# A change to a kernel

A Trainium2 kernel in raw Bass. Each change is traced through the code before it is run; then its result is given, and at the end why.

## The inputs

The reference program's inputs, by name, type and shape:

~~~text
x: float32 [8, 64, 256, 256]
L0_conv_gn_w: float32 [64]
L0_conv_gn_b: float32 [64]
L0_conv_gate_w: float32 [64, 64]
L0_conv_gate_b: float32 [64]
L0_conv_upd_w: float32 [64, 64]
L0_conv_upd_b: float32 [64]
L1_conv_norm1_w: float32 [64]
L1_conv_norm1_b: float32 [64]
L1_conv_fgn1_w: float32 [64, 2, 3, 3]
L1_conv_fgn1_b: float32 [64]
L1_conv_fgn2_w: float32 [1152, 64, 1, 1]
L1_conv_fgn2_b: float32 [1152]
L1_conv_norm2_w: float32 [64]
L1_conv_norm2_b: float32 [64]
L1_conv_ffn1_w: float32 [128, 64, 1, 1]
L1_conv_ffn1_b: float32 [128]
L1_conv_ffn2_w: float32 [64, 128, 1, 1]
L1_conv_ffn2_b: float32 [64]
~~~

## The kernel

This version passes the check below. Parts that the changes do not touch are left out, as marked.

~~~python
import numpy as np
import concourse.bass as bass
from concourse import mybir
from contextlib import ExitStack
FP32 = mybir.dt.float32
BF16 = mybir.dt.bfloat16
I32 = mybir.dt.int32
ALU = mybir.AluOpType
ACT = mybir.ActivationFunctionType
AX = mybir.AxisListType
C = 64
S = 256
# ... lines 13 to 26 left out
SPAN = ROWS * S
# ... lines 28 to 45 left out
def group_norm_statistics(nc, x_pairs, n_pairs, cst, d_scale, d_shift):
    span = 4096
    chunks = n_pairs * HW // span
    per = span // BLK
    with ExitStack() as stack:
# ... lines 51 to 65 left out
        loaded = m.sems("st_loaded")
        counted = m.sems("st_counted")
        consts = m.sem("st_consts")
        step = m.sem("st_step")
        mean_ready, var_ready = m.sem("st_mean_ready"), m.sem("st_var_ready")
        dev_ready, std_ready = m.sem("st_dev_ready"), m.sem("st_std_ready")
        result_ready, stored = m.sem("st_result_ready"), m.sem("st_stored")
        view = x_pairs.rearrange("a p (n f) -> a n p f", f=span)
        with nc.Block() as block:
            @block.sync
            def _(sp):
# ... lines 77 to 81 left out
                with sp.Fori(0, n_pairs) as a:
                    with sp.Fori(0, HW // span // 2) as i:
                        for s in range(2):
                            sp.wait_ge(counted[s], a * (HW // span // 2) + (i + 1))
                            sp.dma_start(x_in[s][:, :], view[a, i * 2 + s, :, :]).then_inc(loaded[s], 16)
                sp.wait_ge(result_ready, 2)
                sp.dma_start(d_scale, scale[:, :]).then_inc(stored, 16)
                sp.dma_start(d_shift, shift[:, :]).then_inc(stored, 16)
                sp.wait_ge(stored, 32)
            @block.vector
            def _(dve):
                n = [0]
                def link(ins):
                    n[0] += 1
                    ins.then_inc(step, 1)
                    dve.wait_ge(step, n[0])
# ... lines 98 to 100 left out
                with dve.Fori(0, chunks // 2) as i:
                    for s in range(2):
                        dve.wait_ge(loaded[s], i * 16 + 16)
# ... lines 104 to 153 left out
def gated_scan_layer(nc, x_pairs, n_pairs, cst, d_scale, d_shift, d_y, d_xn):
    with ExitStack() as stack:
# ... lines 156 to 200 left out
        def schedule(eng, start_pair, front, middle, back, tail, lag=2):
            with eng.Fori(0, n_pairs) as a:
                def run(stage, i, position):
                    n = i * 2 + position
                    stage(a, n, position % 2, a * NCH + n, a * half + i + position // 2)
                def step(i, s, complete):
                    run(front, i, s)
                    run(middle, i, s - 1)
                    if complete:
                        run(back, i, s - lag)
                    run(tail, i, s - 1)
                start_pair(a)
                run(front, 0, 0)
                step(0, 1, False)
                for i in range(1, lag - 1):
                    for s in range(2):
                        step(i, s, i * 2 + s >= lag)
                with eng.Fori(lag - 1, half) as i:
                    for s in range(2):
                        step(i, s, True)
                run(middle, half, -1)
                run(back, half, -lag)
                run(tail, half, -1)
                for chunk in range(1 - lag, 0):
                    run(back, half, chunk)
        def nothing(*_):
# ... lines 227 to 234 left out
        x_v = x_pairs.rearrange("a p (n f) -> a n p f", f=SPAN)
        y_v = d_y.rearrange("a p (n f) -> a n p f", f=SPAN)
        xn_v = d_xn.rearrange("a p (n f) -> a n p f", f=SPAN)
        with nc.Block() as block:
            @block.sync
            def _(sp):
# ... lines 241 to 251 left out
                def front(a, n, s, k, ks):
                    sp.wait_ge(y_done, k + 1)
                    sp.dma_start(x_in[s][:, :], x_v[a, n, :, :]).then_inc(x_loaded[s], 16)
                schedule(sp, nothing, front, nothing, nothing, nothing)
# ... lines 256 to 259 left out
            def _(pe):
# ... lines 261 to 303 left out
                schedule(pe, start_pair, front, centre, back, variance)
            @block.scalar
            def _(act):
# ... lines 307 to 342 left out
                schedule(act, start_pair, front, squares, back, deviation, lag=3)
            @block.gpsimd
            def _(pool):
# ... lines 346 to 357 left out
                schedule(pool, nothing, front, nothing, nothing, nothing)
# ... lines 359 to 471 left out
BATCH = 8
LOAD = 4
SIGN = -2 ** 31
def forward_spectrum(nc, d_xn, n_images, cst, d_mp):
    n_batches = n_images * C // BATCH
    with ExitStack() as stack:
        m = Memory(nc, stack)
        x_in = [m.sb(f"fs_x{s}", [P, 2, LOAD, S]) for s in range(2)]
# ... lines 480 to 502 left out
        mag_done, stored = m.sem("fs_mag_done"), m.sems("fs_stored")
        x_v = d_xn.rearrange("(b g l) (t p) w -> b g t p l w", g=BATCH // LOAD, l=LOAD, p=P)
# ... lines 505 to 512 left out
        def schedule(eng, batch):
            batch(0, 0, None)
            with eng.Fori(0, n_batches // 2 - 1) as i:
                batch(i * 2 + 1, 1, (i * 2, 0, i))
                batch(i * 2 + 2, 0, (i * 2 + 1, 1, i))
            i = n_batches // 2 - 1
            batch(i * 2 + 1, 1, (i * 2, 0, i))
        last = (n_batches - 1, 1, n_batches // 2 - 1)
        with nc.Block() as block:
            @block.sync
            def _(sp):
                sp.dma_start(forward[:, :, :, :], cst["forward"]).then_inc(consts, 16)
                sp.wait_ge(zeroed, 1)
                with sp.Fori(0, n_border) as j:
                    sp.dma_start(border_v[j, :, 0:PW], zeros[0:C, 0:PW]).then_inc(border, 16)
                    sp.dma_start(border_v[j, :, (S + 1) * PW:FLAT_IN], zeros[0:C, :]).then_inc(border, 16)
                with sp.Fori(0, n_batches) as b:
                    for g in range(2):
                        sp.wait_ge(col_mm, b * BATCH + (g + 1) * LOAD)
                        for t in range(2):
                            sp.dma_start(x_in[g][:, t, :, :], x_v[b, g, t, :, :, :]).then_inc(x_loaded[g], 16)
                sp.wait_ge(border, 32 * n_border)
            @block.tensor
            def _(pe):
                pe.sem_inc(col_mm, BATCH)
                pe.sem_inc(spec_mm, 2)
                pe.wait_ge(consts, 16)
                def along_height(b, c):
                    k = b * BATCH + c
                    if c % LOAD == 0:
                        pe.wait_ge(x_loaded[c // LOAD], b * 32 + 32)
                    pe.wait_ge(col_copied, k + 1)
                    pe.wait_ge(col_mirrored, k + 1)
                    for wt in range(2):
                        for t in range(2):
                            ins = pe.matmul(ps_col[c % 2][:, wt, 0:2 * KW],
                                            x_in[c // LOAD][:, t, c % LOAD, wt * P:wt * P + P],
                                            forward[:, t, 0, :], start=(t == 0), stop=(t == 1))
                    ins.then_inc(col_mm, 1)
                def along_width(k, c):
                    pe.wait_ge(col_copied, k + 3)
                    pe.wait_ge(col_mirrored, k + 3)
                    pe.wait_ge(spec_copied, k + 1)
                    z = by_col[c % 2]
                    for kt in range(2):
                        for wt in range(2):
                            for ri in range(2):
                                left = z[:, wt, ri * KW:ri * KW + P] if kt == 0 else mirrored[c % 2][:, wt, ri, :]
                                ins = pe.matmul(ps_spec[c % 2][:, kt, 0:2 * KW], left,
                                                forward[:, wt, 0 if ri == 0 else 1 + kt, :],
                                                start=(wt == 0 and ri == 0), stop=(wt == 1 and ri == 1))
                    ins.then_inc(spec_mm, 1)
                def batch(n, s, former):
                    for c in range(BATCH):
                        along_height(n, c)
                        if c or former:
                            along_width(n * BATCH + (c - 1), (c - 1) % BATCH)
                schedule(pe, batch)
                along_width(n_batches * BATCH - 1, BATCH - 1)
            @block.scalar
            def _(act):
                act.sem_inc(col_copied, 2)
                act.sem_inc(spec_copied, 2)
                for s in range(2):
                    act.sem_inc(stored[s], 16)
                act.wait_ge(zeroed, 2)
                def copy_columns(k, c):
                    act.wait_ge(col_mm, k + (BATCH + 1))
                    act.wait_ge(spec_mm, k + 1)
                    act.activation(by_col[c % 2][:, :, :], ps_col[c % 2][:, :, 0:2 * KW], ACT.Copy).then_inc(col_copied, 1)
                def copy_spectrum(k, c, s, n):
                    act.wait_ge(spec_mm, k + 3)
                    if c == 0:
                        act.wait_ge(phase_done, n)
                    act.activation(spec[s][:, c, :, :], ps_spec[c % 2][:, :, 0:2 * KW], ACT.Identity,
                                   bias=tiny[:, 1:2]).then_inc(spec_copied, 1)
                def polar(step, n, s, ns):
                    re, im = re_im(s)
                    if step == 0:
                        act.wait_ge(spec_copied, n * BATCH + (BATCH + 2))
                        act.wait_ge(phase_done, n + 1)
                        act.activation(work_a[:, :, :], re, ACT.Square)
                        act.activation(work_b[:, :, :], im, ACT.Square).then_inc(squared, 1)
                    elif step == 1:
# ... lines 597 to 606 stand in the diff
                    elif step == 5:
                        act.wait_ge(ratio, n + 1)
                        act.wait_ge(mag_done, n + 1)
                        act.activation(work_b[:, :, :], work_a[:, :, :], ACT.Arctan).then_inc(angle, 1)
                    elif step == 7:
                        act.wait_ge(mag_done, n + 1)
                        act.wait_ge(phase_done, n + 2)
                        for g, plane in enumerate((mag[s], phase[s])):
                            for t in range(2):
                                act.dma_start(rows_v[g, n, t, :, :, :], plane[:, :, t, :]).then_inc(stored[s], 16)
                def batch(n, s, former):
                    for c in range(BATCH):
                        copy_columns(n * BATCH + c, c)
                        if c or former:
                            copy_spectrum(n * BATCH + (c - 1), (c - 1) % BATCH, s if c else 1 - s, n)
                        if former:
                            polar(c, *former)
                schedule(act, batch)
                copy_spectrum(n_batches * BATCH - 1, BATCH - 1, 1, n_batches - 1)
                for c in range(BATCH):
                    polar(c, *last)
                for s in range(2):
                    act.wait_ge(stored[s], n_batches // 2 * 64 + 16)
            @block.gpsimd
            def _(pool):
                for s in range(2):
                    pool.memset(mag[s][:, :, :, :], 0.0)
                    pool.memset(phase[s][:, :, :, :], 0.0)
                pool.memset(zeros[:, :], 0.0).then_inc(zeroed, 1)
                pool.memset(tiny[:, 1:2], 0.0)
                pool.memset(tiny[:, 0:1], 1e-8).then_inc(zeroed, 1)
                def polar(n, s):
                    pool.wait_ge(squared, n + 1)
                    pool.tensor_tensor(work_a[:, :, :], work_a[:, :, :], work_b[:, :, :], ALU.add).then_inc(summed, 1)
                    pool.wait_ge(inverted, n + 1)
                    pool.tensor_tensor(work_a[:, :, :], work_a[:, :, :], re_im(s)[1], ALU.mult).then_inc(ratio, 1)
                with pool.Fori(0, n_batches // 2) as i:
                    for s in range(2):
                        polar(i * 2 + s, s)
            @block.vector
            def _(dve):
                dve.sem_inc(col_mirrored, 2)
                dve.sem_inc(phase_done, 1)
                dve.wait_ge(zeroed, 2)
                def mirror(k, c):
                    dve.wait_ge(col_copied, k + 3)
                    dve.wait_ge(spec_mm, k + 1)
                    for ri in range(2):
                        first = ri * KW
                        ins = dve.tensor_copy(mirrored[c % 2][:, :, ri, :],
                                              by_col[c % 2][:, :, first + 1:first + KW][:, :, ::-1])
                    ins.then_inc(col_mirrored, 1)
                def polar(step, n, s, ns):
                    re, im = re_im(s)
                    if step == 2:
                        dve.wait_ge(spec_copied, n * BATCH + (BATCH + 2))
                        dve.wait_ge(phase_done, n + 1)
                        dve.tensor_scalar(work_c[:, :, :].bitcast(I32), re.bitcast(I32), 2 ** 31 - 1, None,
                                          ALU.bitwise_and).then_inc(real_size, 1)
                        dve.wait_ge(real_size, n + 1)
                        dve.wait_ge(rooted, n + 1)
                        dve.scalar_tensor_tensor(work_a[:, :, :], work_c[:, :, :], 1e-18, work_b[:, :, :],
                                                 ALU.max, ALU.add).then_inc(divisor, 1)
                    elif step == 3:
                        dve.wait_ge(divisor, n + 1)
                        dve.tensor_scalar(work_c[:, :, :], re, 0.0, PI, ALU.is_lt, ALU.mult).then_inc(half_turn, 1)
                        dve.wait_ge(half_turn, n * 2 + 1)
                        c_int = work_c[:, :, :].bitcast(I32)
                        dve.scalar_tensor_tensor(c_int, im.bitcast(I32), SIGN, c_int,
                                                 ALU.bitwise_and, ALU.bitwise_or).then_inc(half_turn, 1)
                    elif step == 6:
                        dve.wait_ge(angle, n + 1)
                        b_int = work_b[:, :, :].bitcast(I32)
                        dve.scalar_tensor_tensor(b_int, re.bitcast(I32), SIGN, b_int,
                                                 ALU.bitwise_and, ALU.bitwise_xor).then_inc(signed, 1)
                        dve.wait_ge(signed, n + 1)
                        dve.wait_ge(half_turn, n * 2 + 2)
                        dve.wait_ge(stored[s], ns * 64 + 16)
                        dve.scalar_tensor_tensor(inner(phase[s]), work_b[:, :, :], 2.0, work_c[:, :, :],
                                                 ALU.mult, ALU.add).then_inc(phase_done, 1)
# ... lines 687 to 691 left out
                schedule(dve, batch)
                for c in range(BATCH):
                    polar(c, *last)
def dynamic_filter(nc, d_mp, n_images, cst, d_f):
# ... lines 696 to 701 left out
    with ExitStack() as stack:
# ... lines 703 to 721 left out
        loaded = m.sem("df_loaded")
# ... lines 723 to 728 left out
        trig_done, result_done, stored = m.sem("df_trig_done"), m.sem("df_result_done"), m.sem("df_stored")
# ... lines 730 to 732 left out
        def schedule(eng, tile_step, between, after):
            def chunk(n, first=False, left=2):
                for it in range(STEPS):
                    steps_left = left * STEPS + STEPS - 1 - it
                    for t in range(2):
                        tile_step(n, it, t, steps_left)
                    after(n, it, left)
                    if not first:
                        between(n - 1, it)
            chunk(0, first=True)
            with eng.Fori(1, N - 2) as n:
                chunk(n)
            chunk(N - 2, left=1)
            chunk(N - 1, left=0)
            for it in range(STEPS):
                between(N - 1, it)
        def nothing(*_):
            pass
        with nc.Block() as block:
            @block.sync
            def _(sp):
# ... lines 754 to 760 left out
                sp.sem_inc(stored, 16)
                def load(n):
                    sp.wait_ge(loaded, n * 32)
                    for g in range(2):
                        sp.dma_start(plane[g * C:g * C + C, bass.ds(n % 3 * WIN, WIN)],
                                     d_mp[g, bass.ds(n // CHUNKS * C, C), bass.ds(n % CHUNKS * CHUNK, WIN)]
                                     ).then_inc(loaded, 16)
                def store(n):
                    sp.wait_ge(result_done, n + 2)
                    sp.wait_ge(stored, n * 32 + 16)
                    for g in range(2):
                        sp.dma_start(d_f[g, bass.ds(n // CHUNKS * C, C), bass.ds(n % CHUNKS * CHUNK, CHUNK)],
                                     turned[g * C:g * C + C, :]).then_inc(stored, 16)
                for n in range(3):
                    load(n)
                sp.wait_ge(window_used, TILES + 2)
                load(3)
                with sp.Fori(1, N - 3) as n:
                    sp.wait_ge(window_used, n * TILES + (TILES + 2))
                    load(n + 3)
                    store(n - 1)
                with sp.Fori(N - 3, N + 1) as n:
                    store(n - 1)
                sp.wait_ge(stored, N * 32 + 16)
            @block.tensor
            def _(pe):
# ... lines 787 to 789 left out
                def convolve(n, it, t):
                    if t == 0:
                        pe.wait_ge(loaded, n * 32 + 32)
# ... lines 793 to 816 left out
                for step in range(AHEAD):
                    for t in range(2):
                        convolve(step // STEPS, step % STEPS, t)
                schedule(pe, tile_step, nothing, nothing)
            @block.scalar
            def _(act):
# ... lines 823 to 843 left out
                def between(n, it):
# ... lines 845 to 852 left out
                    elif it == 2:
# ... lines 854 to 857 left out
                    elif it == 3:
# ... lines 859 to 861 left out
                        act.preload_act_table_set("natural_log_exp_and_others")
                def after(n, it, left):
                    if it == LEAD - 2:
# ... lines 865 to 869 left out
                        act.preload_act_table_set("natural_log_exp_and_others")
                for step in range(AHEAD):
                    copy_conv(step // STEPS, step % STEPS)
                act.wait_ge(conv_copied, LEAD * 2 + 2)
                activate(0, 0, LEAD)
                act.preload_act_table_set("natural_log_exp_and_others")
                schedule(act, tile_step, between, after)
            @block.gpsimd
            def _(pool):
# ... lines 879 to 895 left out
                schedule(pool, tile_step, nothing, nothing)
            @block.vector
            def _(dve):
# ... lines 899 to 905 left out
                dve.wait_ge(consts, 7 * 16)
                dve.tensor_copy(neg_identity[:, :], neg_identity32[:, :])
                for row in range(3):
                    dve.memset(conv_w[:, row, 3, 0, :], 0.0)
                    dve.memset(conv_w[:, row, 0, 1, :], 0.0)
                    for tap in range(3):
                        for odd in range(2):
                            ins = dve.tensor_scalar(conv_w[:, row, tap + odd, odd, :], group_of[:, :],
                                                    conv_taps[:, row * 3 + tap:row * 3 + tap + 1], None, ALU.mult)
                ins.then_inc(prepared, 1)
                def find_max(T, t):
                    dve.wait_ge(logit_mm, T + 1)
                    dve.tensor_reduce(largest[t][:, :], logits(t).rearrange("p b (c q) -> p q b c", q=TILE),
                                      AX.XY, ALU.max).then_inc(max_done, 1)
                def tile_step(n, it, t, steps_left):
                    T = tile_of(n, it, t)
                    if steps_left or not t:
                        find_max(T + 1, 1 - t)
                    first = plane[:, bass.ds(n % 3 * WIN + at(it, t), TILE)]
                    window = bass.AP(tensor=first.tensor, offset=first.offset,
                                     ap=[list(first.ap[0]), [PW, 3], [1, 3], [1, TILE]])
                    w = terms[t]
                    dve.wait_ge(sum_done, T + 1)
                    dve.wait_ge(exped, T + 3)
                    dve.tensor_tensor(w[:, 1, :, :].rearrange("p (a b) q -> p a b q", a=3),
                                      w[:, 0, :, :].rearrange("p (a b) q -> p a b q", a=3), window,
                                      ALU.mult).then_inc(window_used, 1)
                    dve.wait_ge(window_used, T + 3)
                    dve.tensor_tensor(partial[t][:, 1, :, :], w[:, 1, 0:4, :], w[:, 1, 4:8, :], ALU.add).then_inc(halved, 1)
                def between(n, it):
                    base = n % 2 * CHUNK
                    whole = sums[:, 1, bass.ds(base, CHUNK)]
                    if it == 1:
                        dve.wait_ge(inverted, n + 1)
                        dve.tensor_tensor(whole, whole, sums[:, 0, bass.ds(base, CHUNK)], ALU.mult).then_inc(divided, 1)
                        dve.wait_ge(stored, n * 32 + 16)
                        dve.wait_ge(divided, n + 2)
                        dve.tensor_scalar(turned[C:P, :], sums[C:P, 1, bass.ds(base, CHUNK)], PI_BELOW, -PI_BELOW,
                                          ALU.min, ALU.max).then_inc(filtered, 1)
                    elif it == STEPS - 1:
                        dve.wait_ge(trig_done, n * 2 + 2)
                        dve.tensor_tensor(turned[:, :], turned[:, :], whole, ALU.mult).then_inc(result_done, 1)
                find_max(0, 0)
                schedule(dve, tile_step, between, nothing)
def inverse_spectrum(nc, d_f, n_images, cst, d_x):
    n_batches = n_images * C // LOAD
    with ExitStack() as stack:
        m = Memory(nc, stack)
        f_re = [m.sb(f"is_f_re{s}", [P, 2, LOAD, KW]) for s in range(2)]
        f_im = [m.sb(f"is_f_im{s}", [P, 2, LOAD, KW]) for s in range(2)]
        col_re = [m.sb(f"is_col_re{s}", [P, LOAD, S]) for s in range(2)]
        col_im = [m.sb(f"is_col_im{s}", [P, LOAD, S]) for s in range(2)]
        image = [m.sb(f"is_image{s}", [P, LOAD, 2, S]) for s in range(2)]
        inverse_h = m.sb("is_inverse_h", [P, 2, 3, S])
        inverse_w = m.sb("is_inverse_w", [P, 2, S])
        ps_re = m.ps("is_ps_re", [P, LOAD, S])
        ps_im = m.ps("is_ps_im", [P, LOAD, S])
        ps_x = m.ps("is_ps_x", [P, LOAD, 2, S])
        consts, loaded, stored = m.sem("is_consts"), m.sems("is_loaded"), m.sems("is_stored")
        re_mm, re_copied, fixed_step, fixed = m.sem("is_re_mm"), m.sem("is_re_copied"), m.sem("is_fixed_step"), m.sem("is_fixed")
        im_mm, im_copied, x_mm, x_copied = m.sem("is_im_mm"), m.sem("is_im_copied"), m.sem("is_x_mm"), m.sem("is_x_copied")
        f_v = d_f[:, :, 0:S * PW].rearrange("g (n l) (t p w) -> g n t p l w", l=LOAD, p=P, w=PW)
        x_v = d_x.rearrange("(n l) (t p) w -> n t p l w", l=LOAD, p=P)
        def schedule(eng, real, imaginary, image_of):
            real(0, 0, 0)
            with eng.Fori(0, n_batches // 2 - 1) as i:
                for s in range(2):
                    imaginary(i * 2 + s, s, i)
                    real(i * 2 + (s + 1), 1 - s, i + s)
                    image_of(i * 2 + s, s, i)
            i = n_batches // 2 - 1
            imaginary(i * 2, 0, i)
            real(i * 2 + 1, 1, i)
            image_of(i * 2, 0, i)
            imaginary(i * 2 + 1, 1, i)
            image_of(i * 2 + 1, 1, i)
        def nothing(*_):
            pass
        with nc.Block() as block:
            @block.sync
# ... lines 986 to 1003 stand in the diff
                pe.wait_ge(consts, 32)
                def along_height(n, s, out, tables, copied, signal):
                    for c in range(LOAD):
                        if c % 2 == 0:
                            pe.wait_ge(copied, n * 2 + (c // 2 + 1))
                        for t in range(2):
                            for ri, part in enumerate((f_re, f_im)):
                                ins = pe.matmul(out[:, c, :], part[s][:, t, c, 0:P], inverse_h[:, t, tables[ri], :],
                                                start=(t == 0 and ri == 0), stop=(t == 1 and ri == 1))
# ... lines 1013 to 1019 stand in the diff
                    along_height(n, s, ps_im, (2, 0), im_copied, im_mm)
                def along_width(n, s, ns):
                    for c in range(LOAD):
                        pe.wait_ge(re_copied, n * 2 + (c // 2 + 3))
                        pe.wait_ge(im_copied, n * 2 + (c // 2 + 3))
                        pe.wait_ge(x_copied, n * LOAD + (c + 1))
                        for t in range(2):
                            for ri, part in enumerate((col_re, col_im)):
                                ins = pe.matmul(ps_x[:, c, t, :], part[s][:, c, t * P:t * P + P], inverse_w[:, ri, :],
                                                start=(ri == 0), stop=(ri == 1))
                        ins.then_inc(x_mm, 1)
                schedule(pe, real_part, imaginary_part, along_width)
            @block.scalar
            def _(act):
                act.sem_inc(re_copied, 2)
                act.sem_inc(im_copied, 2)
                def copy(n, s, out, source, ready, signal, credits):
                    for b in range(2):
                        act.wait_ge(ready, n * 2 + (b + 1 + credits))
                        act.activation(out[s][:, 2 * b:2 * b + 2, :], source[:, 2 * b:2 * b + 2, :],
                                       ACT.Copy).then_inc(signal, 1)
                def copy_re(n, s, ns):
                    act.wait_ge(x_copied, n * LOAD)
# ... lines 1043 to 1049 stand in the diff
                for s in range(2):
                    dve.sem_inc(stored[s], 16)
                def fix(n, s, ns):
                    dve.wait_ge(re_mm, n * 2 + 2)
                    dve.tensor_copy(f_im[s][:, :, :, 0], f_re[s][:, :, :, KW - 1])
                    dve.tensor_scalar(f_re[s][:, :, :, 0], f_im[s][:, :, :, KW - 1], -1.0, None, ALU.mult).then_inc(fixed, 1)
                def copy_x(n, s, ns):
                    dve.wait_ge(stored[s], ns * 32 + 16)
                    for c in range(LOAD):
                        dve.wait_ge(x_mm, n * LOAD + (c + 1))
                        dve.tensor_copy(image[s][:, c, :, :], ps_x[:, c, :, :]).then_inc(x_copied, 1)
                schedule(dve, fix, nothing, copy_x)
def feed_forward(nc, d_y, d_x, n_pairs, cst, out_pairs):
    N = n_pairs * NCH
    with ExitStack() as stack:
        m = Memory(nc, stack)
        y = [m.sb(f"ff_y{s}", [P, SPAN]) for s in range(2)]
        x = [m.sb(f"ff_x{s}", [P, SPAN]) for s in range(2)]
        x1 = [m.sb(f"ff_x1{s}", [P, SPAN]) for s in range(2)]
        result = [m.sb(f"ff_result{s}", [P, SPAN]) for s in range(2)]
        square = m.sb("ff_square", [P, SPAN])
        centered = [m.sb(f"ff_centered{s}", [P, SPAN]) for s in range(2)]
        normed = [m.sb(f"ff_normed{i}", [P, BLK]) for i in range(2)]
        hidden = [m.sb(f"ff_hidden{i}", [P, 2, BLK]) for i in range(2)]
        std, rstd = m.sb("ff_std", [PACK, P]), m.sb("ff_rstd", [PACK, P])
        center = m.sb("ff_center", [P, P])
        var_pack = m.sb("ff_var_pack", [P, LNJ, PACK])
        spread32 = m.sb("ff_spread32", [3 * PACK, LNJ, P])
        spread = m.sb("ff_spread", [3 * PACK, LNJ, P], BF16)
        parts = m.sb("ff_parts", [3 * PACK, P], BF16)
        middle_part = m.sb("ff_middle_part", [PACK, P], BF16)
        w1_raw, w1 = m.sb("ff_w1_raw", [P, 2 * C]), m.sb("ff_w1", [P, 2 * C])
        w2 = m.sb("ff_w2", [2 * C, C])
        b1_raw, b1, b2 = m.sb("ff_b1_raw", [2 * C, 1]), m.sb("ff_b1", [2 * C, 1]), m.sb("ff_b2", [P, 1])
        ln_wb = m.sb("ff_ln_wb", [P, 2])
        eps = m.sb("ff_eps", [P, 1])
        ps_center = [m.ps(f"ff_ps_center{i}", [P, BLK]) for i in range(2)]
        ps_var = ps_center[1]
        ps_spread = [m.ps(f"ff_ps_spread{i}", [P, BLK]) for i in range(2)]
        ps_hidden = [m.ps(f"ff_ps_hidden{i}", [P, BLK]) for i in range(2)]
        ps_out = [m.ps(f"ff_ps_out{i}", [P, BLK]) for i in range(2)]
        consts, prepared, bias_mm = m.sem("ff_consts"), m.sem("ff_prepared"), m.sem("ff_bias_mm")
        loaded, stored = m.sems("ff_loaded"), m.sems("ff_stored")
        added, center_mm, squared = m.sem("ff_added"), m.sem("ff_center_mm"), m.sem("ff_squared")
        var_mm, std_done, rstd_done = m.sem("ff_var_mm"), m.sem("ff_std_done"), m.sem("ff_rstd_done")
        part_step = m.sem("ff_part_step")
        spread_mm, norm_done = m.sem("ff_spread_mm"), m.sem("ff_norm_done")
        first_mm, gelu_done, second_mm, out_done = (m.sem("ff_first_mm"), m.sem("ff_gelu_done"),
                                                    m.sem("ff_second_mm"), m.sem("ff_out_done"))
        cols = lambda t, b: t[:, b * BLK:(b + 1) * BLK]
        y_v = d_y.rearrange("a p (n f) -> a n p f", f=SPAN)
        x_v = d_x.rearrange("(a p) h w -> a p (h w)", p=P).rearrange("a p (n f) -> a n p f", f=SPAN)
        out_v = out_pairs.rearrange("a p (n f) -> a n p f", f=SPAN)
        n_consts = 5 * 16 + 9 * 16
        def schedule(eng, opening, back, closing, first_closing=None):
            opening(0, 0, 0)
            (first_closing or closing)(0, 0, 0)
            with eng.Fori(0, N // 2 - 1) as i:
                for s in (1, 0):
                    k = i * 2 + (2 - s)
                    ks = i + (1 - s)
                    opening(k, s, ks)
                    back(i * 2 + (1 - s), 1 - s, i)
                    closing(k, s, ks)
            opening(N - 1, 1, N // 2 - 1)
            back(N - 2, 0, N // 2 - 1)
            closing(N - 1, 1, N // 2 - 1)
            back(N - 1, 1, N // 2 - 1)
        def nothing(*_):
            pass
        with nc.Block() as block:
            @block.sync
            def _(sp):
                load_layer_norm_constants(sp, cst, center, var_pack, spread32, consts)
                sp.dma_start(w2[:, :], cst["ffn2_wT"]).then_inc(consts, 16)
                sp.dma_start(b1_raw[:, :], cst["ffn1_b"]).then_inc(consts, 16)
                for h in range(2):
                    r = slice(h * C, h * C + C)
                    sp.dma_start(w1_raw[r, :], cst["ffn1_wT"]).then_inc(consts, 16)
                    sp.dma_start(b2[r, :], cst["ffn2_b"]).then_inc(consts, 16)
                    sp.dma_start(ln_wb[r, 0:1], cst["norm2_w"]).then_inc(consts, 16)
                sp.dma_start(ln_wb[0:C, 1:2], cst["norm2_b"]).then_inc(consts, 16)
                def load(k, s, ks):
                    sp.wait_ge(added, k * BLKS + BLKS)
                    sp.dma_start(y[s][:, :], y_v[k // NCH, k % NCH, :, :]).then_inc(loaded[s], 16)
                    sp.dma_start(x[s][:, :], x_v[k // NCH, k % NCH, :, :]).then_inc(loaded[s], 16)
                schedule(sp, load, nothing, nothing)
                for s in range(2):
                    sp.wait_ge(stored[s], N // 2 * 16 + 16)
            @block.gpsimd
            def _(pool):
                pool.sem_inc(added, 2 * BLKS)
                def add(k, s, ks):
                    pool.wait_ge(loaded[s], ks * 32 + 32)
# ... lines 1144 to 1146 left out
                schedule(pool, add, nothing, nothing)
            @block.tensor
            def _(pe):
# ... lines 1150 to 1168 left out
                def network(k, s, ks):
                    per = BLK // P
                    pe.wait_ge(rstd_done, k + 1)
                    for step in range(BLKS + 2):
                        b = step
# ... lines 1174 to 1179 left out
                        b = step - 1
# ... lines 1181 to 1187 left out
                        b = step - 2
# ... lines 1189 to 1195 left out
                schedule(pe, centre, network, variance)
            @block.scalar
            def _(act):
# ... lines 1199 to 1201 left out
                def squares(k, s, ks):
# ... lines 1203 to 1208 left out
                    act.preload_act_table_set("gelu_and_others")
# ... lines 1210 to 1221 left out
                def store(k, s):
                    act.wait_ge(out_done, k * BLKS + 3 * BLKS)
                    act.dma_start(out_v[k // NCH, k % NCH, :, :], result[s][:, :]).then_inc(stored[s], 16)
                def deviation_and_store(k, s, ks):
                    deviation(k, s, ks)
                    store(k - 1, 1 - s)
                schedule(act, squares, gelus, deviation_and_store, deviation)
                store(N - 1, 1)
            @block.vector
            def _(dve):
                dve.sem_inc(norm_done, 2)
                dve.sem_inc(out_done, 2 * BLKS)
                for s in range(2):
                    dve.sem_inc(stored[s], 16)
# ... lines 1236 to 1245 left out
                def norms(k, s, ks):
                    dve.wait_ge(stored[s], ks * 16 + 16)
                    for step in range(BLKS + 2):
                        b = step
# ... lines 1250 to 1254 left out
                        b = step - 2
# ... lines 1256 to 1259 left out
                schedule(dve, nothing, norms, reciprocals)
def build_program(nc, args, out):
# ... lines 1262 to 1267 left out
    d_xn = nc.dram_tensor("xn_scratch", (n_pairs * P, S, S), FP32).ap()
    d_mp = nc.dram_tensor("polar_scratch", (2, n_images * C, FLAT_IN), FP32).ap()
    d_f = nc.dram_tensor("filtered_scratch", (2, n_images * C, FLAT_OUT), FP32).ap()
    d_x = nc.dram_tensor("image_scratch", (n_images * C, S, S), FP32).ap()
# ... lines 1272 to 1305 left out
    run = run_bass_kernel_spmd(nc, [{f"in_{k}": v for k, v in arrays.items()}], core_ids=[0])
    return run.results[0]["out_0"]
~~~

## The check

Each version is built for the chip and then run in the instruction-level simulator with its race detector on. The run must end, and the outputs must be finite and agree with the reference within bounds. A version can fail by a data race, a semaphore race, a deadlock, NaN or inf, wrong values, a read of memory that it has not written, or a refusal by the build. The simulator fills memory that was never written with NaN and refuses most reads of bytes that still belong to an earlier tile.

## Change 1, to the kernel above

~~~diff
--- before.py
+++ after.py
@@ -597,10 +597,12 @@
                         act.wait_ge(summed, n + 1)
                         act.activation(work_b[:, :, :], work_a[:, :, :], ACT.Sqrt).then_inc(rooted, 1)
                     elif step == 3:
+                        act.preload_act_table_set("natural_log_exp_and_others")
                         act.wait_ge(divisor, n + 1)
                         act.activation(work_a[:, :, :], work_a[:, :, :], ACT.Ln).then_inc(log_taken, 1)
                         act.wait_ge(log_taken, n + 1)
                         act.activation(work_a[:, :, :], work_a[:, :, :], ACT.Exp, scale=-1.0).then_inc(inverted, 1)
+                    elif step == 4:
                         act.wait_ge(rooted, n + 1)
                         act.wait_ge(stored[s], ns * 64 + 16)
                         act.activation(inner(mag[s]), work_b[:, :, :], ACT.Identity, bias=tiny[:, 0:1]).then_inc(mag_done, 1)
@@ -986,18 +988,15 @@
             def _(sp):
                 sp.dma_start(inverse_h[:, :, :, :], cst["inverse_h"]).then_inc(consts, 16)
                 sp.dma_start(inverse_w[:, :, :], cst["inverse_w"]).then_inc(consts, 16)
+                for s in range(2):
+                    sp.sem_inc(loaded[s], 16)
                 def load(n, s, ns):
-                    sp.wait_ge(im_mm, n * 2)
+                    sp.wait_ge(im_mm, n * 2 + 2)
+                    sp.wait_ge(loaded[s], ns * 64 + 16)
                     for g, part in enumerate((f_re, f_im)):
                         for t in range(2):
                             sp.dma_start(part[s][:, t, :, :], f_v[g, n, t, :, :, 0:KW]).then_inc(loaded[s], 16)
-                def store(n, s, ns):
-                    sp.wait_ge(x_copied, n * LOAD + 2 * LOAD)
-                    for t in range(2):
-                        sp.dma_start(x_v[n, t, :, :, :], image[s][:, :, t, :]).then_inc(stored[s], 16)
-                schedule(sp, load, nothing, store)
-                for s in range(2):
-                    sp.wait_ge(stored[s], n_batches // 2 * 32 + 16)
+                schedule(sp, load, nothing, nothing)
             @block.tensor
             def _(pe):
                 pe.sem_inc(im_mm, 4)
@@ -1013,7 +1012,7 @@
                         if c % 2:
                             ins.then_inc(signal, 1)
                 def real_part(n, s, ns):
-                    pe.wait_ge(loaded[s], ns * 64 + 64)
+                    pe.wait_ge(loaded[s], ns * 64 + 80)
                     along_height(n, s, ps_re, (0, 1), re_copied, re_mm)
                 def imaginary_part(n, s, ns):
                     pe.wait_ge(fixed, n + 1)
@@ -1043,7 +1042,13 @@
                     copy(n, s, col_re, ps_re, re_mm, re_copied, 0)
                 def copy_im(n, s, ns):
                     copy(n, s, col_im, ps_im, im_mm, im_copied, 4)
-                schedule(act, copy_re, copy_im, nothing)
+                def store(n, s, ns):
+                    act.wait_ge(x_copied, n * LOAD + 2 * LOAD)
+                    for t in range(2):
+                        act.dma_start(x_v[n, t, :, :, :], image[s][:, :, t, :]).then_inc(stored[s], 16)
+                schedule(act, copy_re, copy_im, store)
+                for s in range(2):
+                    act.wait_ge(stored[s], n_batches // 2 * 32 + 16)
             @block.vector
             def _(dve):
                 dve.sem_inc(x_copied, LOAD)
~~~

### Trace

1. Hunks in order.
 a. forward_spectrum, scalar polar: a table preload of `"natural_log_exp_and_others"` opens step 3; the `rooted` wait, the `stored[s]` wait and the Identity write of `inner(mag[s])` move into a new `elif step == 4`. It touches work_b, mag, tiny, mag_done.
 b. inverse_spectrum, sync: `sp.sem_inc(loaded[s], 16)` for both slots; load waits `im_mm` at n*2+2 (was n*2) and `loaded[s]` at ns*64+16; store and the final stored waits leave SP, and its schedule is load only.
 c. tensor: real_part waits ns*64+80 (was +64).
 d. scalar: store, with the same x_copied wait and two DMAs, plus the final stored waits, now stand on ACT. It touches image, d_x, stored.

2. Hunk a, is step 4 ever reached? `batch` runs `polar(c, *former)` for c in 0..7, and the tail runs `polar(c, *last)` for the same range. Step 4 therefore runs once per batch. The printed chain goes on with `elif step == 5`, so no older step 4 branch is shadowed. mag_done still gains one per batch, and step 5's `mag_done, n + 1` follows on the same engine.

3. Can work_b change between Sqrt and the moved read? Its writers are Square (step 0), Sqrt (step 1), Arctan (step 5) and DVE's XOR (step 6). Arctan waits mag_done n+1, which the moved activation increments. XOR waits `angle, n + 1`. The next Square waits phase_done n+1, which follows the previous batch's step 6. During steps 3 to 4, Pool writes work_a only. DVE's step 3 writes work_c. The value read is Sqrt's.

4. Could mag[s] still be in flight to DRAM? The `stored[s], ns * 64 + 16` wait moves with the write. Per batch step 7 issues four DMAs of 16, which is 64, over a credit of 16. For ns = 1 the wait is 80, met only by all four of ns = 0. Those were issued a batch and more earlier. Step 7 waits mag_done before the plane is sent.

5. Does the delay make a cycle? At c = 4 ACT first runs copy_columns and copy_spectrum, which need PE and, behind it, DVE's mirror. DVE at c = 3 needs divisor, its own product, and at c = 6 needs angle from ACT's step 5. No printed wait off ACT uses mag_done. Lines 687 to 691 of DVE are left out; nothing printed suggests a wait on it there. Pool's ratio needs `inverted`, still in step 3.

6. Preload: the call and the set name already occur in dynamic_filter, inside a Fori there too. The Trainium skill's page "ScalarE: Activation LUTs" says that set holds both exp and ln. Sqrt of step 1 is earlier on ACT's strict FIFO. What follows before Arctan is Ln, Exp, Copy and Identity; the page puts copy and identity in every set, and says the back end loads before any activation that needs another set. No wrong table follows.

7. Hunk b, the loaded counts. Slots: load(0,0,0), then `real(i * 2 + (s + 1), 1 - s, i + s)` gives (1,1,0), (2,0,1), (3,1,1), (4,0,2). For ns = 0 SP waits 16, supplied by its own sem_inc. Four DMAs bring 80; PE waits 0*64+80 = 80. For ns = 1 SP waits 80 and PE 144. The last, with ns = n_batches//2 - 1, fits the same form. Can a later load's partial increments satisfy PE's 80? load(2) needs im_mm 6, after PE passed real(0) and imaginary(0), so no. SP's wait too is met only by the whole earlier group.

8. Does load(n) overwrite operands still read? With store off SP, the order store(n-2) before load(n) is gone, so the im_mm wait has to carry everything. `pe.sem_inc(im_mm, 4)` plus two per batch: after batch m it is 4+2(m+1). load(0) needs 2 and load(1) needs 4, both the credit. load(2) needs 6, which is batch 0 complete. A middle load(9) needs 20 = 4+2*8, batches 0 to 7. The last load N-1 needs 2N, batches up to N-3. So batch n-2 has finished its imaginary matmuls, and its real matmuls lie earlier in PE order, where the skill says matmuls start and complete in program order. The old n*2 would have covered only batch n-3.

9. And DVE's fix, which reads and writes f_re[s] and f_im[s]? imaginary_part(n-2) waits `fixed, n - 1`, raised by the second instruction of fix(n-2). The first instruction carries no increment; it stands ahead on a strict FIFO queue. Does the tensor_copy's completion follow? The VectorE page says the next op does not start until the pipe empties, but also that this is no data-visibility fence. That same edge already guards PE's read of f_im[..., 0] in imaginary_part, written by that first copy, so the new load needs nothing beyond what PE's read needs. The load lies later still, behind sixteen matmuls. The DMA-on-DMA overlap of load(n-2) and load(n) is covered by step 7's SP wait.

10. Hunk d, counts of store. x_copied starts at LOAD = 4 and gains four per batch: after copy_x(n) it is 4n+8, exactly `n * LOAD + 2 * LOAD`. image[s] is complete when sent. copy_x(2) waits stored[0] at 48 = 16 + two DMAs of 16. Final: n_batches//2*32+16, matching the credit and all stores of a slot, so d_x has landed before ACT leaves the block.

11. Does store stall ACT into a cycle? ACT order: copy_re(0), copy_im(0), copy_re(1), store(0), copy_im(1), copy_re(2), store(1). store(0) needs copy_x(0), which needs PE's along_width(0) and DVE past fix(1). fix(1) needs re_mm 4 from real(1), which needs load(1) (im_mm 4, at hand) and re_copied 3 and 4 from copy_re(0). along_width(0) needs re_copied and im_copied up to 4, both raised before store(0). Middle: store(k) needs copy_im(k), copy_re(k), and real(k+1) for fix(k+1); load(k+1) needs imaginary(k-1), already issued. Tail: copy_im(N-2), copy_re(N-1), store(N-2), copy_im(N-1), store(N-1); DVE and PE follow the same order. It runs through.

12. Does ACT's DMA fit the engine? The skill lets ACT issue HWDGE, SBUF to DRAM without cast; step 7 in forward_spectrum does likewise with stored. The DVE credit on stored precedes copy_x's x_copied increments, hence precedes the DMA. col_re reuse stays on copy_re's x_copied wait, n*LOAD, which means batch n-2 was consumed.

13. Weighing. No fault was found. The riskiest access is load(n) into f_re[s] and f_im[s] once SP no longer waits for stores; `sp.wait_ge(im_mm, n * 2 + 2)` closes it, with `loaded[s]` for the DMA pair. What remains is the unseen DVE lines and the unincremented copy in fix. The forecast is a pass.

Verdict before the run: it passes the check (chance of passing: 92 in 100).

### Result

The version passed the check.

## Why change 1 passed

A near version failed with a data race:

~~~text
RaceCondition: Single-core race (core 0)
WRITE(is_f_re0) without proper synchronization with prior op WRITE(is_f_re0) that updates is_loaded_0 to 16, but this WRITE only waited on is_loaded_0 >= 0. Both are SDMA packets (numbered per (queue, engine) ring, over the whole run, in the order their producers registered them): prior is packets on HWDGE queue of SP (qSPDynamicHW) engines 0,1,2,3,4,5,6,7,8,9,10,11,12,13,14,15 (#1154 on engine 0); current is packets on HWDGE queue of SP (qSPDynamicHW) engines 0,1,2,3,4,5,6,7,8,9,10,11,12,13,14,15 (#1162 on engine 0): same ring (engine 0), but no packet from #1154 up to (not including) #1162 c [cut]
[cut]
~~~

From that version to this one:

~~~diff
--- before.py
+++ after.py
@@ -989,6 +989,9 @@
                 sp.dma_start(inverse_h[:, :, :, :], cst["inverse_h"]).then_inc(consts, 16)
                 sp.dma_start(inverse_w[:, :, :], cst["inverse_w"]).then_inc(consts, 16)
+                for s in range(2):
+                    sp.sem_inc(loaded[s], 16)
                 def load(n, s, ns):
-                    sp.wait_ge(im_mm, n * 2)
+                    sp.wait_ge(im_mm, n * 2 + 2)
+                    sp.wait_ge(loaded[s], ns * 64 + 16)
                     for g, part in enumerate((f_re, f_im)):
                         for t in range(2):
@@ -1010,5 +1013,5 @@
                             ins.then_inc(signal, 1)
                 def real_part(n, s, ns):
-                    pe.wait_ge(loaded[s], ns * 64 + 64)
+                    pe.wait_ge(loaded[s], ns * 64 + 80)
                     along_height(n, s, ps_re, (0, 1), re_copied, re_mm)
                 def imaginary_part(n, s, ns):
~~~

Moving the stores to ACT takes a guard away from SP. In the kernel before the change SP ran `store` for batch n-2 before `load` of batch n, and that store's `x_copied` wait, (n-2)*LOAD + 2*LOAD, implied that PE had consumed that slot. With `schedule(sp, load, nothing, nothing)` only the waits inside `load` protect `f_re[s]` and `f_im[s]`.

The near version kept `sp.wait_ge(im_mm, n * 2)`. PE opens with `pe.sem_inc(im_mm, 4)`, so load(2), which asks for 4, is met by the credit alone. Its DMA may write `is_f_re0` while load(0) is in flight. The message names this kind of pair: two SDMA writes of `is_f_re0`, the earlier raising `is_loaded_0` to 16, the later having waited only for 0. That the pair is load(0) and load(2) is likely; the message gives packet numbers. The same ring does not help: the DMA page says two DMAs through one engine are not ordered.

In this version load(2) needs `im_mm` 6, so imaginary(0) is complete, and `loaded[0]` 80, the credit of 16 plus all four DMAs of load(0). PE's wait moves to ns*64 + 80 to match the credit. Both waits came together; either one alone is not run.

The trace in hindsight. The forecast was right. Step 8 decided it: it saw that the store no longer stands between loads on SP, and counted that the old `im_mm` value covered only batch n-3, which for load(2) is no batch at all. Step 7 gave the second guard: 80 is reached only by the credit and the whole earlier group. Step 5 rested on left-out DVE lines for `mag_done`; the pass shows no deadlock there. The doubt of step 9, the first copy in `fix` without an increment, raised no report in the simulator; that settles nothing about the chip.

To carry over. When a store moves off the queue that also issues the loads, find which wait of that store protected the load's buffer. Then recount the load's own wait with its opening credit: here `im_mm` n*2 against a credit of 4 lets load(2) through unguarded.
